# A change to a kernel

A Trainium2 kernel in raw Bass. Each change is traced through the code before it is run; then its result is given, and at the end why.

## The kernel

This version passes the check below. Parts that the changes do not touch are left out, as marked.

~~~python
import concourse.bass as bass
from concourse import mybir
from contextlib import ExitStack
F32 = mybir.dt.float32
F32R = mybir.dt.float32r
BF16 = mybir.dt.bfloat16
I32 = mybir.dt.int32
ALU = mybir.AluOpType
ACT = mybir.ActivationFunctionType
AX = mybir.AxisListType
P = 128
CHUNK = 128
SUB = 4
TILE = SUB * CHUNK
# ... lines 15 to 18 left out
def build_program(nc, x_in, Wq, Wk, Wv, Wo, bo, W8, w8_scale, ffn_bias, Wgates, gate_bias,
                  ln_w, ln_b, Wrouter, W1, W2, W3, Ws1, Ws2, Ws3, out):
    B, T_LEN, E = x_in.shape
    HEADS = 16
    D = E // HEADS
    QUADS = 4
    DV = D + 1
# ... lines 26 to 29 left out
    EXPERTS = Wrouter.shape[1]
    HID = W1.shape[2]
    HSH = Ws1.shape[1]
    ROUTED = EXPERTS * HID
    HALL = ROUTED + HSH
    NJ = -(-HALL // P)
    NJR = ROUTED // P
# ... lines 37 to 42 stand in the diff
    QV = 4 * DV
    assert ROUTED % P == 0 and W_COLS % NT == 0 and E == P and TPB % 2 == 0
    x_tiles = x_in.rearrange("b (n s p) e -> (b n) p s e", p=P, s=SUB)
    out_tiles = out.rearrange("b (n s p) e -> (b n) p s e", p=P, s=SUB)
    with ExitStack() as ctx:
        def sb(name, shape, dt=F32):
            return ctx.enter_context(nc.sbuf_tensor(name, shape, dt))
        def bank(name, shape, dt=F32):
# ... lines 51 to 57 left out
        in_quad = sb("in_quad", [P, 4])
        keep = sb("keep", [P, PAIRS])
        carry = sb("carry", [P, 1])
        ones_row = sb("ones_row", [1, P])
# ... lines 62 to 64 left out
        wT = sb("wT", [P, 8, P])
        wT_hi = sb("wT_hi", [P, 8, P], F32R)
        wT_lo = sb("wT_lo", [P, 8, P], F32R)
        w8T = sb("w8T", [P, P], BF16)
        rows = sb("rows", [1, 6, P])
        rows_bc = sb("rows_bc", [P, 5, P])
        ones_r = sb("ones_r", [1, P], F32R)
        o_bias_hi = sb("o_bias_hi", [1, SUB, P], F32R)
        o_bias_lo = sb("o_bias_lo", [1, SUB, P], F32R)
        gate_b = sb("gate_b", [P, 3])
        gate_bh = sb("gate_bh", [P, 2])
# ... lines 76 to 91 left out
        w_nat = sb1("w_nat", [P, 9, P])
        w8_raw = sb1("w8_raw", [P, P, 2], I32)
        w_ff = sb1("w_ff", [P, W_COLS])
# ... lines 95 to 101 left out
        kT = [sb1(f"kT{p}", [P, TILE]) for p in range(2)]
        k_heads = [sb1(f"k_heads{p}", [P, 4 * SUB, 4, 32]) for p in range(2)]
        k_tok = [sb1(f"k_tok{p}", [P, SUB, P]) for p in range(2)]
        v_tok = [sb1(f"v_tok{p}", [P, SUB, HEADS, DV]) for p in range(2)]
# ... lines 106 to 177 left out
        pb = [bank(f"bank{n}", [P, 512]) for n in range(8)]
        ps_scores = pb[0:4]
        ps_proj = pb[5]
        ps_numT = pb[6][:, 0:2 * CHUNK]
        ps_kv = pb[4][:, 0:HEADS * DV]
        ps_num = pb[7][:, 0:4 * 64]
        ps_attnT = pb[7][:, 256:256 + P]
        ps_wo = pb[7][:, 384:384 + P]
        ps_g = (pb[0], pb[1], pb[4])
        ps_u = pb[2:4]
# ... lines 188 to 195 stand in the diff
            "wT_hi_ready wT_split xThi_ready xTlo_ready xT_ps xT_ready q_ps expq_ready expq_min q_ready k_ps expk_ready expk_min k_ready v_ps v_ready "
            "ktok_ps ktok_ready kheads_v kheads_p vown_ready vown_set num_turned numT_ready span_set xbo_ready "
# ... lines 198 to 201 left out
            "x2T_ps x2T_ready x2hi_ready x2lo_ready o_bias_hi_ready f_ps tf_ready i_ps ti_ready z_ps tz_ready o_ps to_ready "
# ... lines 203 to 221 left out
        def _(sp):
            def load_x(t, p, first=False):
                if not first:
                    sp.wait_ge(s["x_loaded"], 16 * t)
                    settled(sp)
                    sp.wait_ge(s["xT_ps"], t - 1)
                    settled(sp)
                    sp.wait_ge(s["xbo_ready"], t - 1)
                    settled(sp)
                sp.dma_start(x_cur[p][:], x_tiles[bass.ds(t, 1)].rearrange("o p s e -> (o p) s e")
                             if not isinstance(t, int) else x_tiles[t]).then_inc(s["x_loaded"], 16)
# ... lines 233 to 243 stand in the diff
            def store(t):
                sp.wait_ge(s["x4_ready"], SUB * (t + 1))
                settled(sp)
                sp.dma_start(out_tiles[bass.ds(t, 1)].rearrange("o p s e -> (o p) s e"), x4[:])\
                  .then_inc(s["out_stored"], 16)
            with sp.Fori(0, NT) as t:
                store(t)
# ... lines 251 to 286 stand in the diff
                    act.wait_ge(s["xT_ps"], t + 1)
                    act.wait_ge(s["v_ps"], t)
                    nc.scalar.activation(xT[:], ps_proj[:], ACT.Copy).then_inc(s["xT_ready"], 1)
                    act.wait_ge(s["k_ps"], t)
                    act.wait_ge(s["xTlo_ready"], t)
                    nc.scalar.activation(xT_hi[:], ps_proj[:], ACT.Copy).then_inc(s["xThi_ready"], 1)
# ... lines 293 to 296 left out
                    act.wait_ge(s["v_ones"], 2)
# ... lines 298 to 300 left out
                elif part == 1:
                    act.wait_ge(s["q_ps"], t + 1)
                    act.wait_ge(s["k_ready"], t)
                    nc.scalar.activation(exp_qk[:], ps_proj[:], ACT.Exp).then_inc(s["expq_ready"], 1)
                elif part == 2:
                    act.wait_ge(s["k_ps"], t + 1)
                    act.wait_ge(s["q_ready"], t + 1)
                    nc.scalar.activation(exp_qk[:], ps_proj[:], ACT.Exp).then_inc(s["expk_ready"], 1)
# ... lines 309 to 314 left out
            def own_values(t, p, b):
# ... lines 316 to 322 left out
                for r in range(4):
                    nc.scalar.activation(v_own[p][32 * r:32 * r + 32, :, QUADS * b:QUADS * (b + 1), r, 0:D],
                                         v_tok[p][32 * b:32 * b + 32, :, r::4, 0:D],
                                         ACT.Copy).then_inc(s["vown_ready"], 1)
            def chunk_turned(c):
                act.wait_ge(s["attnT_ps"], c + 1)
                act.wait_ge(s["wo_ps"], c)
                nc.scalar.activation(attnT[:], ps_attnT, ACT.Copy).then_inc(s["attnT_ready"], 1)
            def chunk_sums(c):
                act.wait_ge(s["attn_num_ps"], 4 * c + 4)
                act.wait_ge(s["num_turned"], c)
                nc.scalar.activation(numT[:], ps_numT[0:64 + QV], ACT.Copy).then_inc(s["numT_ready"], 1)
# ... lines 335 to 341 left out
            def attn_tile(t, p, last=False):
                for n in range(SUB):
                    c = SUB * t + n
                    begun = not (isinstance(c, int) and c == 0)
# ... lines 346 to 350 left out
                    if not last:
                        for b in ((), (0, 1), (2,), (3,))[n]:
# ... lines 353 to 360 stand in the diff
            attn_tile(1, 1)
# ... lines 362 to 368 left out
            def layer_norm(k, t, dst, src):
                act.wait_ge(rs_r[k], 2 * t + 2)
# ... lines 371 to 377 stand in the diff
                    nc.scalar.activation(xqT[:], ps_a[:], ACT.Copy, bias=-MAGIC).then_inc(s["xqT_ready"], 1)
                elif step == 11:
                    if not (isinstance(t, int) and t < 2):
# ... lines 381 to 383 left out
                elif step == 16:
# ... lines 385 to 387 left out
                    nc.scalar.activation(x2T_hi[:], ps_a[:], ACT.Copy).then_inc(s["x2hi_ready"], 1)
                    act.wait_ge(s["o_ps"], t)
                    nc.scalar.activation(x2T[:], ps_a[:], ACT.Copy).then_inc(s["x2T_ready"], 1)
# ... lines 391 to 404 left out
                elif step == 25:
# ... lines 406 to 408 left out
                    nc.scalar.activation(tanh_o[p][:].rearrange("p s e -> p (s e)"), ps_a[:], ACT.Tanh, scale=0.5)\
                      .then_inc(s["to_ready"], 1)
            def emit(t, p, step):
                if step == 5:
                    act.wait_ge(s["caff_ready"], t)
                    layer_norm(1, t, lambda n: c_norm[:, n, :], lambda n: ps_b[:, P * n:P * n + P])
                elif step == 10:
                    act.wait_ge(s["caff_ready"], t + 1)
                    act.wait_ge(s["h2_ready"], t)
                    nc.scalar.activation(tanh_c[:], c_aff[:], ACT.Tanh).then_inc(s["tc_ready"], 1)
                elif step == 15:
                    if not (isinstance(t, int) and t < 2):
                        act.wait_ge(s["ymoe_ready"], t - 1)
                    layer_norm(2, t, lambda n: x3[p][:, n, :], lambda n: y_lstm[:, n, :])
                elif step == 17:
                    act.wait_ge(s["x3T_ps"], t + 1)
                    if not (isinstance(t, int) and t < 2):
                        act.wait_ge(s["u_ps"], NJ * (t - 1))
                    nc.scalar.activation(x3T_hi[p][:], ps_b[:], ACT.Copy).then_inc(s["x3hi_ready"], 1)
                elif step == 21:
                    act.wait_ge(s["gap_ready"], t + 1)
                    act.wait_ge(s["route_step"], ROUTE * t)
                    nc.scalar.activation(tanh_gap[:], gap[:], ACT.Tanh, scale=0.5).then_inc(s["tgap_ready"], 1)
                elif step == 27:
                    act.wait_ge(s["wT_ps"], t + 1)
                    if not (isinstance(t, int) and t < 2):
                        act.wait_ge(s["w_ps"], NJR * (t - 1))
                    nc.scalar.activation(w_partsT[p][:], ps_b[0:16, :], ACT.Copy).then_inc(s["wT_ready"], 1)
            def block_silu(t, p, j):
                n = NJ * t + j
                m = units(j)
                act.wait_ge(s["g_ps"], n + 1)
                if not (isinstance(n, int) and n < 2):
                    act.wait_ge(s["hid_ready"], n - 1)
                nc.scalar.activation(silu_g[j % 2][0:m], ps_g[j % 3][0:m], ACT.Silu).then_inc(s["silu_ready"], 1)
            def block_high(t, p, j):
                n = NJ * t + j
                b = (NJ * p + j) % 4
                m = units(j)
                act.wait_ge(s["hid_ready"], n + 1)
                if not (isinstance(n, int) and n < 4):
                    act.wait_ge(s["down_ps"], n - 3)
                    act.wait_ge(s["lo_ready"], n - 3)
                nc.scalar.activation(hid_hi[b][0:m], hid[j % 2][0:m], ACT.Copy).then_inc(s["hi_ready"], 1)
            def finish(t):
                act.wait_ge(s["down_ps"], NJ * (t + 1))
                act.wait_ge(s["y_ps"], t)
                nc.scalar.activation(yT[:], ps_y[:], ACT.Copy).then_inc(s["yT_ready"], 1)
            def finish_norm(t):
                act.wait_ge(s["out_stored"], 16 * t)
                layer_norm(3, t, lambda n: x4[:, n, :], lambda n: y_moe[:, n, :])
            def moe_tile(t, p, last=False):
                begun = not (isinstance(t, int) and t == 0)
                for j in range(NJ):
# ... lines 463 to 473 left out
                    elif not last:
                        block_silu(t + 1, 1 - p, ahead - NJ)
                        if ahead == NJ:
                            block_high(t, p, NJ - 1)
                        else:
                            block_high(t + 1, 1 - p, ahead - NJ - 1)
                    elif ahead == NJ:
                        block_high(t, p, NJ - 1)
                    if not last:
# ... lines 483 to 497 stand in the diff
                moe_tile(2 * i, 0)
# ... lines 499 to 504 left out
        def _(pool):
# ... lines 506 to 517 left out
            nc.gpsimd.memset(ones_row[:], 1.0).then_inc(s["one_set"], 1)
            pool.wait_ge(s["one_set"], 5)
            nc.gpsimd.memset(minus_half[:], -0.5).then_inc(s["consts_ready"], 1)
# ... lines 521 to 526 stand in the diff
                                        pattern=[[-32, 4], [1, CHUNK]], channel_multiplier=-1).then_inc(s["span_set"], 1)
                pool.wait_ge(s["span_set"], r + 1)
            for p in range(2):
                nc.gpsimd.memset(v_own[p][:], 0.0).then_inc(s["vown_set"], 1)
            pool.wait_ge(s["vown_set"], 2)
            for p in range(2):
# ... lines 533 to 546 stand in the diff
                    pool.wait_ge(s["yattn_ready"], SUB * (t - 1))
                settled(pool)
                nc.gpsimd.tensor_tensor(x_bo[p][:], x_cur[p][:],
                                        rows_bc[:, 0:1, :].to_broadcast([P, SUB, E]), ALU.add)\
                  .then_inc(s["xbo_ready"], 1)
# ... lines 552 to 565 left out
            def attn_rstd(t):
# ... lines 567 to 578 left out
                nc.gpsimd.tensor_tensor(a_shift[:], a_minus[:], a_rstd[:], ALU.mult).then_inc(s["arstd_ready"], 1)
            def split_weights(t):
                cols = bass.ds(t * WSLICE, WSLICE)
                nc.gpsimd.tensor_copy(w_hi[:, cols], w_ff[:, cols]).then_inc(s["ff_hi"], 1)
                pool.wait_ge(s["ff_hi"], t + 1)
                settled(pool)
# ... lines 585 to 593 stand in the diff
            nc.gpsimd.tensor_copy(w_router_hi[:], w_router[:]).then_inc(s["router_hi"], 1)
            pool.wait_ge(s["router_hi"], 1)
            nc.gpsimd.tensor_tensor(w_router_lo[:], w_router[:], w_router_hi[:].bitcast(F32), ALU.subtract)\
              .then_inc(s["router_ready"], 1)
            pool.wait_ge(s["wl_ff"], 16 * 7)
# ... lines 599 to 607 left out
            def select_experts(n):
# ... lines 609 to 611 left out
                nc.gpsimd.affine_select(out=sel16[:], in_=sel16[:], compare_op=ALU.is_ge, fill=0.0, base=HID * e0,
                                        pattern=[[1, ROUTED]], channel_multiplier=-HID).then_inc(s["sel_r_ready"], 1)
                pool.wait_ge(s["sel_r_ready"], 4 * n + 2)
                nc.gpsimd.affine_select(out=sel16[:], in_=sel16[:], compare_op=ALU.is_ge, fill=0.0,
                                        base=HID - 1 - HID * e0,
                                        pattern=[[-1, ROUTED]], channel_multiplier=HID).then_inc(s["sel_r_ready"], 1)
# ... lines 618 to 650 left out
            def recur(t, p, step):
                if step == 1:
                    pool.wait_ge(s["yffn_ready"], t)
                    settled(pool)
                    nc.gpsimd.tensor_tensor(x1_b[:], x1_all[:, bass.ds(SUB * t, SUB), :],
                                            rows_bc[:, 1:2, :].to_broadcast([P, SUB, E]), ALU.add)\
                      .then_inc(s["x1b_ready"], 1)
                elif step == 9:
                    norm_std(0, t, LN_EPS)
                elif step == 21:
                    pool.wait_ge(s["tf_ready"], t + 1)
                    pool.wait_ge(s["cell_ready"], t)
                    settled(pool)
                    nc.gpsimd.tensor_scalar(f_gate[:], tanh_f[:], 1.0, 0.5, ALU.add, ALU.mult)\
                      .then_inc(s["f_ready"], 1)
            def emit(t, p, step):
                if step == 3:
                    norm_std(1, t, 4 * LN_EPS)
                elif step == 13:
                    norm_std(2, t, LN_EPS)
            def block_low(t, p, j):
                n = NJ * t + j
                b = (NJ * p + j) % 4
                m = units(j)
                pool.wait_ge(s["hi_ready"], n + 1)
                if not (isinstance(n, int) and n < 4):
                    pool.wait_ge(s["down_ps"], n - 3)
                settled(pool)
                nc.gpsimd.tensor_tensor(hid_lo[b][0:m], hid[j % 2][0:m], hid_hi[b][0:m].bitcast(F32), ALU.subtract)\
                  .then_inc(s["lo_ready"], 1)
            def moe_tile(t, p, last=False):
                for j in range(NJ):
# ... lines 683 to 685 left out
                    ahead = j + AHEAD
                    if ahead <= NJ:
                        block_low(t, p, ahead - 1)
                    elif not last:
                        block_low(t + 1, 1 - p, ahead - NJ - 1)
                    if j == 8 and not (isinstance(t, int) and t == 0):
                        norm_std(3, t - 1, LN_EPS)
# ... lines 693 to 705 stand in the diff
                moe_tile(2 * i, 0)
                moe_tile(2 * i + 1, 1)
# ... lines 708 to 710 left out
        @block.vector
        def _(dve):
# ... lines 713 to 736 stand in the diff
                nc.vector.tensor_scalar(exp_qk[:], exp_qk[:], 1.0, None, ALU.min).then_inc(s["expq_min"], 1)
                dve.wait_ge(s["expq_min"], t + 1)
                if not (isinstance(t, int) and t == 0):
                    dve.wait_ge(s["attn_num_ps"], 4 * SUB * (t - 1))
                nc.vector.scalar_tensor_tensor(qT[p][:], ps_proj[:], 0.0, exp_qk[:], ALU.max, ALU.add)\
                  .then_inc(s["q_ready"], 1)
# ... lines 743 to 749 stand in the diff
                nc.vector.tensor_scalar(exp_qk[:], exp_qk[:], 1.0, None, ALU.min).then_inc(s["expk_min"], 1)
                dve.wait_ge(s["expk_min"], t + 1)
                if not (isinstance(t, int) and t == 0):
# ... lines 753 to 755 left out
                nc.vector.scalar_tensor_tensor(kT[p][:], ps_proj[:], 0.0, exp_qk[:], ALU.max, ALU.add)\
# ... lines 757 to 767 left out
            def update_state(c, par, ends_row=None):
# ... lines 769 to 777 left out
                else:
# ... lines 779 to 782 left out
                    nc.vector.tensor_scalar(state_of(1 - par), quads(kv_sum), keep[:, bass.ds(ends_row, 1)], None,
                                            ALU.mult).then_inc(s["state_ready"], 1)
# ... lines 785 to 821 left out
            def attn_tile(t, p, i, last=False):
                for n in range(SUB):
# ... lines 824 to 847 left out
                    if not last and n == 2:
# ... lines 849 to 857 stand in the diff
            attn_tile(0, 0, None)
# ... lines 859 to 872 left out
            nc.vector.tensor_scalar(x_scale[:], amax_all[:], 1.0 / 127.0, SCALE_EPS, ALU.mult, ALU.max)\
# ... lines 874 to 876 left out
            nc.vector.tensor_scalar(deq_scale[:], rows_bc[:, 2, :], x_scale[:], None, ALU.mult)\
# ... lines 878 to 883 stand in the diff
                    nc.vector.bn_stats(stats[k][:, n, :], src(n)).then_inc(st_r[k], 1)
                for n in range(SUB):
                    dve.wait_ge(st_r[k], SUB * t + n + 1)
# ... lines 887 to 893 stand in the diff
                    nc.vector.tensor_scalar(xq[:], x1_all[:, bass.ds(SUB * t, SUB), :], inv_scale[:], MAGIC,
                                            ALU.mult, ALU.add).then_inc(s["xq_round"], 1)
# ... lines 896 to 916 left out
                elif step == 25:
# ... lines 918 to 930 left out
                    if p == 1:
                        settled(dve)
                        nc.vector.tensor_scalar(carry[:], cell2[p][:, TILE - 1:TILE], keep[:, bass.ds(k, 1)], None,
                                                ALU.mult).then_inc(s["carry_ready"], 1)
                    else:
                        nc.vector.tensor_copy(carry[:], cell2[p][:, TILE - 1:TILE]).then_inc(s["carry_ready"], 1)
            def emit(t, p, step):
# ... lines 938 to 1024 left out
            def block_product(t, p, j):
                n = NJ * t + j
                m = units(j)
                early = isinstance(n, int) and n < 2
                dve.wait_ge(s["silu_ready"], n + 1)
                dve.wait_ge(s["u_ps"], n + 1)
                if not early:
                    dve.wait_ge(s["hi_ready"], n - 1)
                    dve.wait_ge(s["lo_ready"], n - 1)
                if j >= SHARED:
                    nc.vector.tensor_tensor(gu[j % 2][0:m], silu_g[j % 2][0:m], ps_u[j % 2][0:m], ALU.mult)\
                      .then_inc(s["gu_ready"], 1)
                    dve.wait_ge(s["gu_ready"], NJR * t + j - SHARED + 1)
                    dve.wait_ge(s["w_ps"], NJR * t + j - SHARED + 1)
                    nc.vector.tensor_tensor(hid[j % 2][0:m], gu[j % 2][0:m], ps_g[j % 3][0:m], ALU.mult)\
                      .then_inc(s["hid_ready"], 1)
                else:
                    nc.vector.tensor_tensor(hid[j % 2][0:m], silu_g[j % 2][0:m], ps_u[j % 2][0:m], ALU.mult)\
                      .then_inc(s["hid_ready"], 1)
# ... lines 1044 to 1051 left out
            def moe_tile(t, p, k, last=False):
                begun = not (isinstance(t, int) and t == 0)
                for j in range(NJ):
# ... lines 1055 to 1060 left out
                    if ahead < NJ:
                        block_product(t, p, ahead)
                    elif not last:
                        block_product(t + 1, 1 - p, ahead - NJ)
                    if not last:
                        recur(t + 2, p, k, 2 * j + 1)
                    if begun and j == 7:
# ... lines 1068 to 1080 stand in the diff
                moe_tile(2 * i, 0, None)
                moe_tile(2 * i + 1, 1, i + 1)
# ... lines 1083 to 1087 left out
        def _(pe):
            def turn(dst, src):
                return nc.tensor.transpose(dst, src, ident[0:src.shape[0], 0:src.shape[0]])
            def product3(o, w1, w0, x_hi, x_lo, first, last):
# ... lines 1092 to 1114 stand in the diff
                for n in range(SUB):
                    ins = turn(ps_proj[:, P * n:P * n + P], x_cur[p][:, n, :])
                ins.then_inc(s["xT_ps"], 1)
            def project_q(t):
# ... lines 1119 to 1121 left out
                product3(ps_proj[:], wT_hi[:, 0, :], wT_lo[:, 0, :], xT_hi[:], xT_lo[:], True, True).then_inc(s["q_ps"], 1)
            def project_k(t):
                pe.wait_ge(s["q_ready"], t + 1)
                product3(ps_proj[:], wT_hi[:, 1, :], wT_lo[:, 1, :], xT_hi[:], xT_lo[:], True, True).then_inc(s["k_ps"], 1)
            def project_v(t):
                pe.wait_ge(s["xT_ready"], t + 1)
                pe.wait_ge(s["xThi_ready"], t + 1)
                for n in range(SUB):
                    ins = nc.tensor.matmul(ps_proj[:, P * n:P * n + P], xT[:, P * n:P * n + P], wT[:, 2, :],
                                           start=True, stop=True)
                ins.then_inc(s["v_ps"], 1)
            def k_transposed(t, p):
                pe.wait_ge(s["k_ready"], t + 1)
                for n in range(SUB):
                    ins = turn(ps_proj[:, P * n:P * n + P], kT[p][:, P * n:P * n + P])
                ins.then_inc(s["ktok_ps"], 1)
            def score(c, n, p, t, g):
# ... lines 1139 to 1145 left out
                for b in range(4):
                    ins = nc.tensor.matmul(ps_scores[g][:, CHUNK * b:CHUNK * (b + 1)],
                                           k_heads[p][rows32, 4 * n + b, :, :].rearrange("p r j -> p (r j)"),
                                           qT[p][rows32, CHUNK * n:CHUNK * (n + 1)], start=True, stop=True)
                ins.then_inc(s["score_ps"], 1)
# ... lines 1151 to 1164 left out
            def attend(c, n, p, t, g):
# ... lines 1166 to 1168 left out
                rows = slice(64 * (g % 2), 64 * (g % 2) + QV)
                for b in range(4):
                    ins = nc.tensor.matmul(ps_numT[rows, CHUNK * (g // 2) + 32 * b:CHUNK * (g // 2 + 1)],
# ... lines 1172 to 1175 left out
            def sums_turned(c):
                pe.wait_ge(s["numT_ready"], c + 1)
                pe.wait_ge(s["yattn_ready"], c)
                for half in range(2):
                    ins = turn(ps_num[:, CHUNK * half:CHUNK * half + 64 + QV], numT[:, CHUNK * half:CHUNK * (half + 1)])
                ins.then_inc(s["num_turned"], 1)
            def attn_transposed(c):
                pe.wait_ge(s["attn_ready"], c + 1)
                turn(ps_attnT, attn[:].rearrange("p h d -> p (h d)")).then_inc(s["attnT_ps"], 1)
            def out_project(c):
                pe.wait_ge(s["attnT_ready"], c + 1)
                nc.tensor.matmul(ps_wo, attnT[:], wT[:, 3, :], start=True, stop=True).then_inc(s["wo_ps"], 1)
            def attn_tile(t, p, last=False):
                for n in range(SUB):
# ... lines 1190 to 1218 left out
                    if more:
# ... lines 1220 to 1230 stand in the diff
            attn_tile(0, 0)
# ... lines 1232 to 1237 left out
            sums_turned(NC - 1)
            attn_transposed(NC - 1)
# ... lines 1240 to 1249 stand in the diff
                elif step == 5:
                    pe.wait_ge(s["xqT_ready"], t + 1)
                    for n in range(SUB):
                        ins = nc.tensor.matmul(ps_a[:, P * n:P * n + P], xqT[:, P * n:P * n + P], w8T[:],
                                               start=True, stop=True)
                    ins.then_inc(s["q8_ps"], 1)
                elif step == 15:
                    pe.wait_ge(nm_r[0], SUB * (t + 1))
                    pe.wait_ge(s["deq_done"], t + 1)
                    for n in range(SUB):
                        ins = turn(ps_a[:, P * n:P * n + P], x2[p][:, n, :])
                    ins.then_inc(s["x2T_ps"], 1)
# ... lines 1262 to 1267 left out
                elif step == 25:
# ... lines 1269 to 1273 left out
                    for n in range(SUB):
                        ins = nc.tensor.matmul(ps_a[:, P * n:P * n + P], x2T[:, P * n:P * n + P], wT[:, 6, :],
                                               start=False, stop=(n == SUB - 1))
                    ins.then_inc(s["o_ps"], 1)
            def emit(t, p, step):
                if step == 1:
                    pe.wait_ge(s["cell_ready"], t + 1)
                    if not (isinstance(t, int) and t == 0):
                        pe.wait_ge(s["wT_ready"], t)
                    for n in range(SUB):
                        ins = turn(ps_b[:, P * n:P * n + P], cell2[p][:, P * n:P * n + P])
                    ins.then_inc(s["cellT_ps"], 1)
                elif step == 17:
                    pe.wait_ge(nm_r[2], SUB * (t + 1))
                    pe.wait_ge(nm_r[1], SUB * (t + 1))
                    if not (isinstance(t, int) and t < 2):
                        pe.wait_ge(s["ymoe_ready"], t - 1)
                    for n in range(SUB):
                        ins = turn(ps_b[:, P * n:P * n + P], x3[p][:, n, :])
                    ins.then_inc(s["x3T_ps"], 1)
                elif step == 19:
                    pe.wait_ge(s["x3hi_ready"], t + 1)
                    pe.wait_ge(s["x3lo_ready"], t + 1)
                    pe.wait_ge(s["router_ready"], 1)
                    for n in range(SUB):
                        o = ps_b[:, EXPERTS * n:EXPERTS * (n + 1)]
                        tok = slice(P * n, P * n + P)
                        nc.tensor.matmul(o, x3T_hi[p][:, tok], w_router_hi[:], start=True, stop=False)
                        nc.tensor.matmul(o, x3T_lo[p][:, tok], w_router_hi[:], start=False, stop=False)
                        ins = nc.tensor.matmul(o, x3T_hi[p][:, tok], w_router_lo[:], start=False, stop=True)
                    ins.then_inc(s["logit_ps"], 1)
                elif step == 27:
                    pe.wait_ge(s["route_step"], ROUTE * (t + 1))
                    for n in range(SUB):
                        ins = turn(ps_b[0:16, P * n:P * n + P], w_parts[:, n, :, :].rearrange("p a e -> p (a e)"))
                    ins.then_inc(s["wT_ps"], 1)
            def ff(at, m, k=P):
                return w_hi[0:k, at:at + m], w_lo[0:k, at:at + m]
            def up(t, p, j):
                n = NJ * t + j
                m = units(j)
                early = isinstance(n, int) and n < 2
                if j == 0:
                    pe.wait_ge(s["x3hi_ready"], t + 1)
                    pe.wait_ge(s["x3lo_ready"], t + 1)
                last_of_bank = n - 3 if j >= 3 else n - 2
                if not (isinstance(n, int) and n < 3):
                    pe.wait_ge(s["hid_ready"], last_of_bank + 1)
                product3(ps_g[j % 3][0:m], *ff(P * block_of(j), m), x3T_hi[p][:], x3T_lo[p][:], True, True).then_inc(s["g_ps"], 1)
                if not early:
                    pe.wait_ge(s["hid_ready"], n - 1)
                product3(ps_u[j % 2][0:m], *ff(HALL + P * block_of(j), m), x3T_hi[p][:], x3T_lo[p][:], True, True)\
                    .then_inc(s["u_ps"], 1)
            def spread(t, p, j):
                if j >= SHARED:
                    if j == SHARED:
                        pe.wait_ge(s["wT_ready"], t + 1)
                    pe.wait_ge(s["silu_ready"], NJ * t + j + 1)
                    nc.tensor.matmul(ps_g[j % 3][:], sel16_r[:, P * block_of(j):P * block_of(j) + P], w_partsT[p][:], start=True, stop=True)\
                      .then_inc(s["w_ps"], 1)
# ... lines 1334 to 1343 left out
            def finish(t):
                pe.wait_ge(s["yT_ready"], t + 1)
                pe.wait_ge(nm_r[1], SUB * (min(t + 3, NT) if isinstance(t, int) else t + 3))
# ... lines 1347 to 1349 left out
                for n in range(SUB):
                    ins = turn(ps_b[:, P * n:P * n + P], yT[:, P * n:P * n + P])
                ins.then_inc(s["y_ps"], 1)
            def moe_tile(t, p, last=False):
                for j in range(NJ):
# ... lines 1355 to 1359 left out
                    if more:
                        up(nt, np_, nj)
                    down(t, p, j)
                    if more:
                        spread(nt, np_, nj)
                    if j == 4 and not (isinstance(t, int) and t == 0):
                        finish(t - 1)
# ... lines 1367 to 1382 stand in the diff
                moe_tile(2 * i, 0)
# ... lines 1384 to 1411 left out
~~~

## The check

Each version is built for the chip and then run in the instruction-level simulator with its race detector on. The run must end, and the outputs must be finite and agree with the reference within bounds. A version can fail by a data race, a semaphore race, a deadlock, NaN or inf, wrong values, a read of memory that it has not written, or a refusal by the build. The simulator fills memory that was never written with NaN and refuses most reads of bytes that still belong to an earlier tile.

## Change 1, to the kernel above

~~~diff
--- before.py
+++ after.py
@@ -37,6 +37,8 @@
     LASTK = HALL - (NJ - 1) * P
     SHARED = NJ - NJR
     ROUTE = 21
+    STEPS = 2 * NJ
+    LAG = 14
     AHEAD = 3
     W_COLS = 2 * HALL + NJ * P
     WSLICE = W_COLS // NT
@@ -188,8 +190,10 @@
         ps_y = pb[5]
         ps_a = pb[6]
         ps_b = pb[7]
+        ps_a2 = pb[0]
+        first_block = 18
         s = {n: sem(n) for n in (
-            "wl_square wl_int8 wl_rows wl_cols wl_router wl_ff x_loaded out_stored "
+            "wl_square wl_gates wl_int8 wl_rows wl_cols wl_router wl_ff x_loaded out_stored "
             "z_set consts_ready one_set v_ones state_zero ff_pad_zero "
             "w_tr w_tr_copied w8_cast w8T_ready rows_bc_ps rows_bc_ready o_bias_ready gate_bh_ready "
             "quad_ready router_hi router_ready sel_r_ready ff_hi ff_split "
@@ -233,11 +237,30 @@
             load_x(0, 0, first=True)
             for n, w in enumerate((Wq, Wk, Wv, Wo)):
                 sp.dma_start(w_nat[:, n, :], w).then_inc(s["wl_square"], 16)
+            for n, r in enumerate((bo, ffn_bias, None, ln_w, ln_b, gate_bias[2 * P:3 * P])):
+                src = w8_scale.rearrange("n o -> o n") if r is None else r.rearrange("(o n) -> o n", o=1)
+                sp.dma_start(rows[:, n, :], src).then_inc(s["wl_rows"], 16)
+            gb = gate_bias.rearrange("(g p o) -> g p o", p=P, o=1)
+            for n, g in enumerate((0, 1, 3)):
+                sp.dma_start(gate_b[:, n:n + 1], gb[g]).then_inc(s["wl_cols"], 16)
             sp.wait_ge(s["x_loaded"], 16)
             load_x(1, 1, first=True)
-            sp.dma_start(w_nat[:, 4:8, :], Wgates.rearrange("(g p) d -> p g d", p=P)).then_inc(s["wl_square"], 16)
+            sp.dma_start(w_nat[:, 4:8, :], Wgates.rearrange("(g p) d -> p g d", p=P)).then_inc(s["wl_gates"], 16)
             sp.dma_start(w8_raw[:].rearrange("p k w -> p (k w)"), W8.bitcast(I32)).then_inc(s["wl_int8"], 16)
             sp.dma_start(w_router[:], Wrouter).then_inc(s["wl_router"], 16)
+            col = 0
+            for routed, shared in ((W1, Ws1), (W2, Ws2)):
+                sp.dma_start(w_ff[:, col:col + ROUTED].rearrange("c (e h) -> c e h", e=EXPERTS),
+                              routed.rearrange("e c h -> c e h")).then_inc(s["wl_ff"], 16)
+                sp.dma_start(w_ff[:, col + ROUTED:col + HALL], shared).then_inc(s["wl_ff"], 16)
+                col += HALL
+            sp.dma_start(w_ff[:, col:col + NJR * P].rearrange("p (j c) -> p j c", j=NJR),
+                          W3.rearrange("e h c -> (e h) c").rearrange("(j p) c -> p j c", p=P)).then_inc(s["wl_ff"], 16)
+            sp.dma_start(w_ff[:, col + NJR * P:col + (NJ - 1) * P].rearrange("p (j c) -> p j c", j=NJ - 1 - NJR),
+                          Ws3[0:(NJ - 1 - NJR) * P, :].rearrange("(j p) c -> p j c", p=P)).then_inc(s["wl_ff"], 16)
+            sp.wait_ge(s["ff_pad_zero"], 1)
+            sp.dma_start(w_ff[0:LASTK, col + (NJ - 1) * P:col + NJ * P],
+                          Ws3[(NJ - 1 - NJR) * P:HSH, :]).then_inc(s["wl_ff"], 16)
             with sp.Fori(1, PAIRS) as i:
                 load_x(2 * i, 0)
                 load_x(2 * i + 1, 1)
@@ -251,36 +274,18 @@
             sp.wait_ge(s["out_stored"], 16 * NT)
         @block.scalar
         def _(act):
-            for n, r in enumerate((bo, ffn_bias, None, ln_w, ln_b, gate_bias[2 * P:3 * P])):
-                src = w8_scale.rearrange("n o -> o n") if r is None else r.rearrange("(o n) -> o n", o=1)
-                act.dma_start(rows[:, n, :], src).then_inc(s["wl_rows"], 16)
-            gb = gate_bias.rearrange("(g p o) -> g p o", p=P, o=1)
-            for n, g in enumerate((0, 1, 3)):
-                act.dma_start(gate_b[:, n:n + 1], gb[g]).then_inc(s["wl_cols"], 16)
-            col = 0
-            for routed, shared in ((W1, Ws1), (W2, Ws2)):
-                act.dma_start(w_ff[:, col:col + ROUTED].rearrange("c (e h) -> c e h", e=EXPERTS),
-                              routed.rearrange("e c h -> c e h")).then_inc(s["wl_ff"], 16)
-                act.dma_start(w_ff[:, col + ROUTED:col + HALL], shared).then_inc(s["wl_ff"], 16)
-                col += HALL
-            act.dma_start(w_ff[:, col:col + NJR * P].rearrange("p (j c) -> p j c", j=NJR),
-                          W3.rearrange("e h c -> (e h) c").rearrange("(j p) c -> p j c", p=P)).then_inc(s["wl_ff"], 16)
-            act.dma_start(w_ff[:, col + NJR * P:col + (NJ - 1) * P].rearrange("p (j c) -> p j c", j=NJ - 1 - NJR),
-                          Ws3[0:(NJ - 1 - NJR) * P, :].rearrange("(j p) c -> p j c", p=P)).then_inc(s["wl_ff"], 16)
-            act.wait_ge(s["ff_pad_zero"], 1)
-            act.dma_start(w_ff[0:LASTK, col + (NJ - 1) * P:col + NJ * P],
-                          Ws3[(NJ - 1 - NJR) * P:HSH, :]).then_inc(s["wl_ff"], 16)
-            for b in range(2):
+            def weights_out(b):
                 act.wait_ge(s["w_tr"], b + 1)
-                nc.scalar.activation(wT[:, 4 * b:4 * b + 4, :], ps_scores[b][:].rearrange("p (n c) -> p n c", n=4),
+                nc.scalar.activation(wT[:, 4 * b:4 * b + 4, :], pb[(0, 6)[b]][:].rearrange("p (n c) -> p n c", n=4),
                                      ACT.Copy).then_inc(s["w_tr_copied"], 1)
-            act.wait_ge(s["w_tr"], 3)
-            nc.scalar.activation(w8T[:], ps_scores[2][:, 0:P], ACT.Copy).then_inc(s["w8T_ready"], 1)
-            for b, (lo, hi) in enumerate(((0, 4), (4, 5))):
-                act.wait_ge(s["rows_bc_ps"], b + 1)
-                nc.scalar.activation(rows_bc[:, lo:hi, :],
-                                     (ps_scores[3], ps_proj)[b][:, 0:(hi - lo) * P].rearrange("p (n c) -> p n c", c=P),
-                                     ACT.Copy).then_inc(s["rows_bc_ready"], 1)
+            def rows_out():
+                act.wait_ge(s["w_tr"], 3)
+                act.wait_ge(s["rows_bc_ps"], 2)
+                nc.scalar.activation(w8T[:], pb[7][:, 0:P], ACT.Copy).then_inc(s["w8T_ready"], 1)
+                nc.scalar.activation(rows_bc[:, 0:4, :], pb[3][:].rearrange("p (n c) -> p n c", c=P), ACT.Copy)\
+                  .then_inc(s["rows_bc_ready"], 1)
+                nc.scalar.activation(rows_bc[:, 4:5, :], pb[7][:, P:2 * P].rearrange("p (n c) -> p n c", c=P), ACT.Copy)\
+                  .then_inc(s["rows_bc_ready"], 1)
             def front(t, p, part):
                 late = not (isinstance(t, int) and t == 0)
                 if part == 0:
@@ -353,8 +358,13 @@
                             own_values(t + 1, 1 - p, b)
                     if n == 1 and not (isinstance(t, int) and t == 0):
                         attn_norm(t - 1, 1 - p)
+            weights_out(0)
             for part in range(SUB):
                 front(0, 0, part)
+                if part == 0:
+                    weights_out(1)
+                if part == 1:
+                    rows_out()
             for b in range(4):
                 own_values(0, 0, b)
             attn_tile(0, 0)
@@ -371,7 +381,7 @@
                 for n in range(SUB):
                     nc.scalar.activation(dst(n), src(n), ACT.Identity, bias=shift[k][:, n:n + 1],
                                          scale=rstd[k][:, n:n + 1]).then_inc(nm_r[k], 1)
-            def recur(t, p, step):
+            def recur(t, p, step, ps_a=ps_a):
                 if step == 3:
                     act.wait_ge(s["xqT_ps"], t + 1)
                     act.wait_ge(s["q8_ps"], t)
@@ -483,15 +493,18 @@
                         recur(t + 2, p, 2 * j + 1)
                         emit(t + 1, 1 - p, 2 * j + 1)
             act.wait_ge(s["gate_bh_ready"], 1)
-            for step in range(2 * NJ):
-                recur(0, 0, step)
-            for step in range(2 * NJ):
-                recur(1, 1, step)
-                emit(0, 0, step)
-            for j in range(AHEAD):
-                block_silu(0, 0, j)
-                if j:
-                    block_high(0, 0, j - 1)
+            for step in range(2 * STEPS):
+                if step < STEPS:
+                    recur(0, 0, step)
+                if step >= STEPS:
+                    emit(0, 0, step - STEPS)
+                if 0 <= step - LAG < STEPS:
+                    recur(1, 1, step - LAG, ps_a=ps_a2)
+                for j in range(AHEAD):
+                    if step == STEPS + first_block + 2 * j:
+                        block_silu(0, 0, j)
+                        if j:
+                            block_high(0, 0, j - 1)
             moe_tile(0, 0)
             moe_tile(1, 1)
             with act.Fori(1, PAIRS - 1) as i:
@@ -521,6 +534,8 @@
             pool.wait_ge(s["consts_ready"], 1)
             nc.gpsimd.memset(w_ff[96:P, W_COLS - P:W_COLS], 0.0).then_inc(s["ff_pad_zero"], 1)
             pool.wait_ge(s["ff_pad_zero"], 1)
+            for p in range(2):
+                nc.gpsimd.memset(v_tok[p][:], 1.0).then_inc(s["v_ones"], 1)
             for r in range(4):
                 part = causal[32 * r:32 * r + 32].rearrange("p (b i) -> p b i", b=4)
                 nc.gpsimd.affine_select(out=part, in_=part, compare_op=ALU.is_ge, fill=0.0, base=0,
@@ -533,14 +548,11 @@
                 for r in range(4):
                     nc.gpsimd.memset(v_own[p][32 * r:32 * r + 32, :, :, r, D:DV], 1.0).then_inc(s["vown_set"], 1)
                     pool.wait_ge(s["vown_set"], 3 + 4 * p + r)
-            for p in range(2):
-                nc.gpsimd.memset(v_tok[p][:], 1.0).then_inc(s["v_ones"], 1)
             nc.gpsimd.memset(state[:], 0.0).then_inc(s["state_zero"], 1)
             nc.gpsimd.memset(carry[:], 0.0).then_inc(s["state_zero"], 1)
             nc.gpsimd.memset(keep[:], 1.0).then_inc(s["state_zero"], 1)
             pool.wait_ge(s["state_zero"], 3)
             nc.gpsimd.memset(keep[:, TPB // 2 - 1:TPB // 2], 0.0).then_inc(s["state_zero"], 1)
-            pool.wait_ge(s["rows_bc_ready"], 1)
             def keep_residual(t, p):
                 pool.wait_ge(s["x_loaded"], 16 * (t + 1))
                 if not (isinstance(t, int) and t == 0):
@@ -585,9 +597,10 @@
                 nc.gpsimd.tensor_tensor(w_lo[:, cols], w_ff[:, cols], w_hi[:, cols].bitcast(F32), ALU.subtract)\
                   .then_inc(s["ff_split"], 1)
             x_low(0)
-            keep_residual(0, 0)
             pool.wait_ge(s["quad_ready"], 1)
             split_heads(0, 0)
+            pool.wait_ge(s["rows_bc_ready"], 2)
+            keep_residual(0, 0)
             nc.gpsimd.iota(rev_index[:], pattern=[[0, SUB], [-1, EXPERTS]], base=EXPERTS, channel_multiplier=0,
                            allow_small_or_imprecise_dtypes=True).then_inc(s["consts_ready"], 1)
             pool.wait_ge(s["wl_router"], 16)
@@ -693,13 +706,16 @@
                     if not last:
                         recur(t + 2, p, 2 * j + 1)
                         emit(t + 1, 1 - p, 2 * j + 1)
-            for step in range(2 * NJ):
-                recur(0, 0, step)
-            for step in range(2 * NJ):
-                recur(1, 1, step)
-                emit(0, 0, step)
-            for j in range(AHEAD - 1):
-                block_low(0, 0, j)
+            for step in range(2 * STEPS):
+                if step < STEPS:
+                    recur(0, 0, step)
+                if step >= STEPS:
+                    emit(0, 0, step - STEPS)
+                if 0 <= step - LAG < STEPS:
+                    recur(1, 1, step - LAG)
+                for j in range(1, AHEAD):
+                    if step == STEPS + first_block + 2 * j:
+                        block_low(0, 0, j - 1)
             moe_tile(0, 0)
             moe_tile(1, 1)
             with pool.Fori(1, PAIRS - 1) as i:
@@ -713,24 +729,23 @@
             dve.wait_ge(s["consts_ready"], 1)
             nc.vector.tensor_reduce(in_quad[:], head_of[:].rearrange("p g r -> p r g"), AX.X, ALU.add)\
               .then_inc(s["quad_ready"], 1)
-            for b in range(2):
+            def split_turned(b):
                 dve.wait_ge(s["w_tr_copied"], b + 1)
                 nc.vector.tensor_copy(wT_hi[:, 4 * b:4 * b + 4, :], wT[:, 4 * b:4 * b + 4, :]).then_inc(s["wT_hi_ready"], 1)
                 dve.wait_ge(s["wT_hi_ready"], b + 1)
                 nc.vector.tensor_tensor(wT_lo[:, 4 * b:4 * b + 4, :], wT[:, 4 * b:4 * b + 4, :],
                                         wT_hi[:, 4 * b:4 * b + 4, :].bitcast(F32), ALU.subtract).then_inc(s["wT_split"], 1)
-            dve.wait_ge(s["wl_int8"], 16)
-            nc.vector.tensor_copy(w_nat[:, 8, :], w8_raw[:, :, 0]).then_inc(s["w8_cast"], 1)
-            dve.wait_ge(s["wl_rows"], 16 * 6)
-            nc.vector.tensor_copy(o_bias_hi[:], rows[:, 5:6, :].to_broadcast([1, SUB, P])).then_inc(s["o_bias_hi_ready"], 1)
-            dve.wait_ge(s["o_bias_hi_ready"], 1)
-            nc.vector.tensor_tensor(o_bias_lo[:], rows[:, 5:6, :].to_broadcast([1, SUB, P]), o_bias_hi[:].bitcast(F32),
-                                    ALU.subtract).then_inc(s["o_bias_ready"], 1)
-            nc.vector.tensor_copy(ones_r[:], ones_row[:]).then_inc(s["o_bias_ready"], 1)
-            dve.wait_ge(s["wl_cols"], 16 * 3)
-            nc.vector.tensor_scalar(gate_bh[:], gate_b[:, 0:2], 0.5, None, ALU.mult).then_inc(s["gate_bh_ready"], 1)
-            dve.wait_ge(s["state_zero"], 4)
-            dve.wait_ge(s["quad_ready"], 1)
+            def parameters():
+                dve.wait_ge(s["wl_rows"], 16 * 6)
+                nc.vector.tensor_copy(o_bias_hi[:], rows[:, 5:6, :].to_broadcast([1, SUB, P])).then_inc(s["o_bias_hi_ready"], 1)
+                dve.wait_ge(s["o_bias_hi_ready"], 1)
+                nc.vector.tensor_tensor(o_bias_lo[:], rows[:, 5:6, :].to_broadcast([1, SUB, P]), o_bias_hi[:].bitcast(F32),
+                                        ALU.subtract).then_inc(s["o_bias_ready"], 1)
+                nc.vector.tensor_copy(ones_r[:], ones_row[:]).then_inc(s["o_bias_ready"], 1)
+                dve.wait_ge(s["wl_cols"], 16 * 3)
+                nc.vector.tensor_scalar(gate_bh[:], gate_b[:, 0:2], 0.5, None, ALU.mult).then_inc(s["gate_bh_ready"], 1)
+                dve.wait_ge(s["state_zero"], 4)
+                dve.wait_ge(s["quad_ready"], 1)
             own_head = head_of[:].rearrange("p g r -> p (g r)").unsqueeze(2).to_broadcast([P, HEADS, DV])
             def front_q(t, p):
                 dve.wait_ge(s["expq_ready"], t + 1)
@@ -743,7 +758,8 @@
             def front_heads(t, p):
                 dve.wait_ge(s["k_ready"], t + 1)
                 for r in (0, 1):
-                    nc.vector.tensor_scalar(k_heads[p][:, :, r, :], kT[p][:].rearrange("p (q j) -> p q j", j=32), in_quad[:, r:r + 1], None, ALU.mult)\
+                    nc.vector.tensor_scalar(k_heads[p][:, :, r, :], kT[p][:].rearrange("p (q j) -> p q j", j=32), in_quad[:, r:r + 1],
+                                            None, ALU.mult)\
                       .then_inc(s["kheads_v"], 1)
             def front_k(t, p):
                 dve.wait_ge(s["expk_ready"], t + 1)
@@ -849,9 +865,14 @@
                         front_heads(t + 1, 1 - p)
                     if n == 0 and not (isinstance(t, int) and t < 2):
                         largest(t - 2)
+            split_turned(0)
+            dve.wait_ge(s["wl_int8"], 16)
+            nc.vector.tensor_copy(w_nat[:, 8, :], w8_raw[:, :, 0]).then_inc(s["w8_cast"], 1)
             front_q(0, 0)
             front_k(0, 0)
             front_heads(0, 0)
+            parameters()
+            split_turned(1)
             dve.wait_ge(s["span_set"], 4)
             for g in range(QUADS):
                 mask(0, g)
@@ -878,6 +899,7 @@
               .then_inc(s["deq_ready"], 1)
             dve.wait_ge(s["scale_ready"], 2)
             dve.wait_ge(s["deq_ready"], 1)
+            dve.wait_ge(s["consts_ready"], 2)
             def layer_stats(k, t, src):
                 for n in range(SUB):
                     dve.wait_ge(mv_r[k], SUB * t)
@@ -887,7 +909,7 @@
                     dve.wait_ge(ve_r[k], 2 * t)
                     settled(dve)
                     nc.vector.bn_aggr(mv[k][:, n, :], stats[k][:, n, :]).then_inc(mv_r[k], 1)
-            def recur(t, p, k, step):
+            def recur(t, p, k, step, ps_a=ps_a):
                 if step == 0:
                     dve.wait_ge(s["xqT_ps"], t)
                     settled(dve)
@@ -1068,13 +1090,16 @@
                         finish_stats(t - 1)
                     if not last:
                         emit(t + 1, 1 - p, 2 * j + 1)
-            for step in range(2 * NJ):
-                recur(0, 0, None, step)
-            for step in range(2 * NJ):
-                recur(1, 1, 0, step)
-                emit(0, 0, step)
-            for j in range(AHEAD):
-                block_product(0, 0, j)
+            for step in range(2 * STEPS):
+                if step < STEPS:
+                    recur(0, 0, None, step)
+                if step >= STEPS:
+                    emit(0, 0, step - STEPS)
+                if 0 <= step - LAG < STEPS:
+                    recur(1, 1, 0, step - LAG, ps_a=ps_a2)
+                for j in range(AHEAD):
+                    if step == STEPS + first_block + 2 * j:
+                        block_product(0, 0, j)
             moe_tile(0, 0, None)
             moe_tile(1, 1, 1)
             with dve.Fori(1, PAIRS - 1) as i:
@@ -1092,23 +1117,19 @@
                 nc.tensor.matmul(o, w1, x_hi, start=first, stop=False)
                 nc.tensor.matmul(o, w1, x_lo, start=False, stop=False)
                 return nc.tensor.matmul(o, w0, x_hi, start=False, stop=last)
-            pe.wait_ge(s["consts_ready"], 1)
-            pe.wait_ge(s["wl_square"], 16 * 5)
-            for b in range(2):
+            def weights_turned(b):
+                pe.wait_ge(s[("wl_square", "wl_gates")[b]], (16 * 4, 16)[b])
                 for n in range(4):
-                    ins = turn(ps_scores[b][:, P * n:P * n + P], w_nat[:, 4 * b + n, :])
+                    ins = turn(pb[(0, 6)[b]][:, P * n:P * n + P], w_nat[:, 4 * b + n, :])
                 ins.then_inc(s["w_tr"], 1)
-            pe.wait_ge(s["w8_cast"], 1)
-            turn(ps_scores[2][:, 0:P], w_nat[:, 8, :]).then_inc(s["w_tr"], 1)
-            pe.wait_ge(s["wl_rows"], 16 * 6)
-            nc.tensor.matmul(ps_scores[3][:], ones_row[:], rows[:, 0:4, :], start=True, stop=True)\
-              .then_inc(s["rows_bc_ps"], 1)
-            nc.tensor.matmul(ps_proj[:, 0:P], ones_row[:], rows[:, 4, :], start=True, stop=True)\
-              .then_inc(s["rows_bc_ps"], 1)
-            pe.wait_ge(s["w_tr_copied"], 2)
-            pe.wait_ge(s["w8T_ready"], 1)
-            pe.wait_ge(s["rows_bc_ready"], 2)
-            pe.wait_ge(s["state_zero"], 4)
+            def rows_spread():
+                pe.wait_ge(s["w8_cast"], 1)
+                turn(pb[7][:, 0:P], w_nat[:, 8, :]).then_inc(s["w_tr"], 1)
+                pe.wait_ge(s["wl_rows"], 16 * 6)
+                nc.tensor.matmul(pb[3][:], ones_row[:], rows[:, 0:4, :], start=True, stop=True)\
+                  .then_inc(s["rows_bc_ps"], 1)
+                nc.tensor.matmul(pb[7][:, P:2 * P], ones_row[:], rows[:, 4, :], start=True, stop=True)\
+                  .then_inc(s["rows_bc_ps"], 1)
             def x_transposed(t, p):
                 pe.wait_ge(s["x_loaded"], 16 * (t + 1))
                 pe.wait_ge(s["ktok_ready"], t)
@@ -1220,11 +1241,20 @@
                         score(c + 1, nn, np_, nt, 2)
                         key_values(c + 1, nn, np_, nt)
                         score(c + 1, nn, np_, nt, 3)
+            pe.wait_ge(s["consts_ready"], 1)
+            weights_turned(0)
             x_transposed(0, 0)
+            pe.wait_ge(s["w_tr_copied"], 1)
             project_v(0)
+            weights_turned(1)
             project_q(0)
+            rows_spread()
             project_k(0)
             k_transposed(0, 0)
+            pe.wait_ge(s["w_tr_copied"], 2)
+            pe.wait_ge(s["w8T_ready"], 1)
+            pe.wait_ge(s["rows_bc_ready"], 2)
+            pe.wait_ge(s["state_zero"], 4)
             key_values(0, 0, 0, 0)
             for g in range(QUADS):
                 score(0, 0, 0, 0, g)
@@ -1240,10 +1270,11 @@
             out_project(NC - 1)
             pe.wait_ge(s["yattn_ready"], NC)
             pe.wait_ge(s["o_bias_ready"], 2)
-            def recur(t, p, step):
+            def recur(t, p, step, ps_a=ps_a):
                 if step == 3:
                     pe.wait_ge(s["xq_ready"], t + 1)
-                    pe.wait_ge(s["to_ready"], t)
+                    if not (isinstance(t, int) and t < 2):
+                        pe.wait_ge(s["to_ready"], t)
                     for n in range(SUB):
                         ins = turn(ps_a[:, P * n:P * n + P], xq[:, n, :])
                     ins.then_inc(s["xqT_ps"], 1)
@@ -1367,16 +1398,21 @@
                     if not last:
                         recur(t + 2, p, 2 * j + 1)
                         emit(t + 1, 1 - p, 2 * j + 1)
-            for step in range(2 * NJ):
-                recur(0, 0, step)
-            for step in range(2 * NJ):
-                recur(1, 1, step)
-                emit(0, 0, step)
             pe.wait_ge(s["ff_split"], NT)
             pe.wait_ge(s["sel_r_ready"], 8)
-            for j in range(AHEAD):
-                up(0, 0, j)
-                spread(0, 0, j)
+            for step in range(2 * STEPS):
+                if step < STEPS:
+                    recur(0, 0, step)
+                if step >= STEPS:
+                    emit(0, 0, step - STEPS)
+                if 0 <= step - LAG < STEPS:
+                    recur(1, 1, step - LAG, ps_a=ps_a2)
+                for j in range(AHEAD):
+                    if step == STEPS + first_block + 2 * j:
+                        if j == 0:
+                            pe.wait_ge(s["to_ready"], 2)
+                        up(0, 0, j)
+                        spread(0, 0, j)
             moe_tile(0, 0)
             moe_tile(1, 1)
             with pe.Fori(1, PAIRS - 1) as i:
~~~

### Trace

1. The hunks in order.
- Constants `STEPS = 2 * NJ`, `LAG = 14`; aliases `ps_a2 = pb[0]`, `first_block = 18`; semaphore `wl_gates`.
- SP takes the `rows`, `gate_b` and `w_ff` loads from ACT; the gate weights count on `wl_gates`.
- ACT prologue becomes `weights_out` and `rows_out`, using banks 0, 6, 3 and 7, woven into `front`.
- ACT, Pool, DVE and PE run tile 1's `recur` 14 steps behind tile 0's; tile 1 uses bank 0. The first blocks start during `emit(0, 0, ...)`.
- Pool moves the `v_tok` memset up and `keep_residual(0, 0)` down.
- DVE prologue becomes `split_turned` and `parameters`; adds `dve.wait_ge(s["consts_ready"], 2)`.
- PE prologue becomes `weights_turned` and `rows_spread`; `recur` step 3 drops its `to_ready` wait for t < 2; the `ff_split` and `sel_r_ready` waits move up.

2. SP counts. `wl_square` receives 4 × 16 and PE waits for 64. `wl_gates` receives 16 and PE waits for 16. `wl_rows` gets 96, `wl_cols` 48. `wl_ff` gets two loads for each of W1 and W2, then three more: 7 × 16 = 112, matching Pool's `16 * 7`. Every wait is for the full total, so partial DMA counts cannot satisfy it. SP's `ff_pad_zero` wait is met by a Pool memset that needs no load.

3. Sizes. The pad memset starts at row 96, so LASTK = 96 is expected. Steps reach 27, so STEPS must be at least 28. A shape such as HID 176 with 8 experts and HSH 352 gives NJR = 11, SHARED = 3, NJ = 14, STEPS = 28; this is inferred, as the shapes are not printed.

4. Prologue banks. PE turns four weights into bank 0 and ACT copies them after `w_tr` 1. PE turns the gates into bank 6, copied after `w_tr` 2. Bank 7 takes the W8 turn in columns 0:128 and a row product in 128:256; bank 3 takes the other rows. Could ACT read bank 7 while PE writes it? `rows_out` waits for `w_tr` 3 and `rows_bc_ps` 2, the last PE write there. The second `start=True` in bank 7 clears bits, not data, as the Trainium skill's PSUM page states, and the turn is finished with accumulation. Before `key_values` and `score`, PE waits for `w_tr_copied` 2, `w8T_ready` 1 and `rows_bc_ready` 2, so later users of these banks are ordered.

5. Prologue progress. PE: turn 0, x transpose, wait `w_tr_copied` 1, `project_v(0)`, gates turn, `project_q(0)`, `rows_spread`, `project_k(0)`.
ACT: `weights_out(0)`, part 0 (needs `xT_ps` 1, `v_ones` 2), `weights_out(1)`, part 1, `rows_out`, part 2.
DVE: `split_turned(0)`, W8 cast, `front_q`, `front_k`, `front_heads`, `parameters`, `split_turned(1)`.
`rows_spread` needs `w8_cast`, issued before `front_q`, so it closes. `project_k` needs `q_ready` 1, which follows `expq_ready` 1. `v_ones` is now set before the mask selections and has no outside wait.

6. Does `project_q(0)` need a split that now comes too late? Lines 1119 to 1121 are left out. `wT_split` reaches 1 before `front_q` and 2 only after `front_heads`. A hidden wait for 2 would close a cycle; a wait for 1 is enough for the q weights it reads. The printed lines do not decide this, so it remains a risk and not a finding.

7. Pool. `x_low(0)` no longer follows a `rows_bc_ready` wait, and reads no rows in what is printed. `split_heads` follows `quad_ready`. `keep_residual` reads `rows_bc[:, 0:1, :]` after `rows_bc_ready` 2, which ACT gives in `rows_out` with no need for `xbo_ready`. SP's load of tile 2 waits for `xbo_ready` 1, which still comes.

8. Does `front_heads(0, 0)` read `in_quad` too early? The `quad_ready` wait moved into `parameters`, after it. `in_quad` is a pointer scalar, the stale-prone case on the Trainium skill's VectorE page, where a semaphore or one intervening DVE op removed the staleness. Between them lie several DVE ops and DVE's own waits: `wT_hi_ready` 1, `expq_min` 1, `expk_min` 1, then `k_ready` 1. DVE's queue is strict FIFO, and `k_ready` is raised by a much later DVE operation. How strictly the detector treats such a wait is unstated; the read is ordered if completion is in order, so a small doubt stays.

9. `parameters` and other moved waits. `o_bias_*` are read by PE after `o_bias_ready` 2; `gate_bh` by ACT after `gate_bh_ready` 1; DVE still waits `state_zero` 4 before attention. `ones_row` precedes `consts_ready` 1. `dve.wait_ge(s["consts_ready"], 2)` is met by Pool's `iota`, whose preceding waits are met in the front phase.

10. Staggered recurrence at STEPS = 28. At step 17 PE runs `recur(1, 1, 3)` in bank 0 while tile 0 keeps bank 6. ACT's `q8_ps` wait for t = 1 was met by tile 0 step 5. At step 25 tile 0 raises `to_ready` 1; at step 30 tile 1's step 16 waits `o_ps` 1, issued at step 25. Does the dropped `to_ready` wait leave bank 0 unordered? Its previous attention users precede `pe.wait_ge(s["yattn_ready"], NC)`. x2T_hi reuse follows `x2T_ps`, issued after tile 0's gate products in PE order; matmuls complete in program order.

11. Does `recur(1)` need something from `emit(0)` too early? It now leads by 14 steps. The printed reuse waits against older tiles are skipped for t < 2, and `tanh_o`, `x2`, `cell2` and `x3` are indexed by p. Several DVE steps are left out.

12. First blocks. `up(0, 0, 0)` comes at step 46, after `recur(1, 1, 25)` at 39; `to_ready` 2 protects bank 0. ACT gives `x3hi_ready` at emit 17; the producer of `x3lo_ready` is not printed. `spread` for j = 0..2 does nothing if SHARED = 3, so no early `wT_ready` wait arises. At 48 ACT does silu 1 and high 0, Pool low 0; at 50 DVE's product 2 needs `hi_ready` 1 and `lo_ready` 1, both given at 48. `up` j = 2 needs `hid_ready` 1, from DVE at 46. Routed block 3 is left to `moe_tile`, after emit 27.

13. The moved `ff_split` and `sel_r_ready` waits: Pool's printed `recur` and `emit` steps contain neither weight split nor selection, so those belong to its earlier work.

14. Weighing. No printed cycle, bank overlap or unwritten read was found. The riskiest new access is tile 1's use of bank 0 beside the first FFN block, closed by `pe.wait_ge(s["to_ready"], 2)`. Remaining risks are a hidden wait on `wT_split` or `x3lo_ready` (deadlock) and, less, the `in_quad` read. The forecast is a pass.

Verdict before the run: it passes the check (chance of passing: 70 in 100).

### Result

The version passed the check.

## Why change 1 passed

A near version failed with a data race:

~~~text
PsumBankConflict: PSUM bank conflict (core 0): Activation READ(bank7) and the earlier PE WRITE(bank7) both use PSUM bank 7, partitions 0-31, and nothing orders them: the earlier instruction is PE instruction #22 and engine Activation is only synchronized with PE instructions through #20.
Prior Instruction I-6248 :  PE Matmult out=[dt.float32@bank7_set+128:[[512, 128], [1, 128]]] in=[dt.float32@rows_set+512:[[768, 1], [1, 128]], dt.float32@ones_row_set:[[128, 1], [1, 128]]] start_tensor_calc=True stop_tensor_calc=True tile_size=(32, 128) tile_position=(0, 0)  update:S[rows_bc_ps]++1
[cut]
~~~

From that version to this one:

~~~diff
--- before.py
+++ after.py
@@ -281,6 +281,6 @@
             def rows_out():
                 act.wait_ge(s["w_tr"], 3)
+                act.wait_ge(s["rows_bc_ps"], 2)
                 nc.scalar.activation(w8T[:], pb[7][:, 0:P], ACT.Copy).then_inc(s["w8T_ready"], 1)
-                act.wait_ge(s["rows_bc_ps"], 2)
                 nc.scalar.activation(rows_bc[:, 0:4, :], pb[3][:].rearrange("p (n c) -> p n c", c=P), ACT.Copy)\
                   .then_inc(s["rows_bc_ready"], 1)
@@ -759,5 +759,6 @@
                 dve.wait_ge(s["k_ready"], t + 1)
                 for r in (0, 1):
-                    nc.vector.tensor_scalar(k_heads[p][:, :, r, :], kT[p][:].rearrange("p (q j) -> p q j", j=32), in_quad[:, r:r + 1], None, ALU.mult)\
+                    nc.vector.tensor_scalar(k_heads[p][:, :, r, :], kT[p][:].rearrange("p (q j) -> p q j", j=32), in_quad[:, r:r + 1],
+                                            None, ALU.mult)\
                       .then_inc(s["kheads_v"], 1)
             def front_k(t, p):
~~~

The tightest new sharing is PSUM bank 7 in the prologue. The earlier kernel kept the turned W8 in `ps_scores[2]` and the row products in `ps_scores[3]` and `ps_proj`, so ACT's read of W8 shared a bank with neither. Now `rows_spread` puts both into `pb[7]`: the turn in columns 0:128, raising `w_tr` to 3, then the product of `rows[:, 4, :]` in columns 128:256, raising `rows_bc_ps` to 2.

The near version read `pb[7][:, 0:P]` after `w_tr` 3 alone. Its message names an ACT read of bank 7 and the PE write `bank7_set+128` with input `rows_set+512`, which is that product. ACT was synchronized through PE #20 (likely the turn), not #22. The columns are disjoint, but the message and the Trainium skill's PSUM page both apply the rule by bank and 32-partition quadrant. The page adds that the chip raises an error and does not stall.

Here `act.wait_ge(s["rows_bc_ps"], 2)` precedes the W8 copy, so both PE writes are complete before ACT touches the bank. The other differing hunk only wraps a line. PE's later waits for `w8T_ready` 1 and `rows_bc_ready` 2 order ACT's reads before the attention writes. A chip run is not run.

The trace in hindsight. The forecast was right. Step 4 decided it: it named both contents of bank 7 and closed the read with `w_tr` 3 and `rows_bc_ps` 2. Step 14 ranked tile 1's bank 0 as riskiest; the near run shows bank 7 was a real edge.

Step 11 is false in "The printed reuse waits against older tiles are skipped for t < 2": `act.wait_ge(s["q8_ps"], t)` and `act.wait_ge(s["o_ps"], t)` have no such guard and ask for 1 at tile 1, as step 10 itself uses.

Step 3's shapes were inferred. Steps 6, 11 and 12 rested partly on left-out lines, and step 13 guessed where the weight work stands. The pass settles the doubts over `wT_split` and `x3lo_ready`, and the checker accepted the `in_quad` read; on the chip that read is not run.

To carry over. When prologue results are repacked so that two PE products share a PSUM bank and 32-partition quadrant, check that the first read there waits for the last PE write to it, or that the later PE write waits for that read, even when the columns are disjoint.
